# A change to a kernel

A Trainium2 kernel in raw Bass. Each change is traced through the code before it is run; then its result is given, and at the end why.

## The inputs

From the reference program:

~~~python
kernel_name = 'mk_conv_attn_hybrid_d2_conv_nhwc128_r4_824e5c'
~~~

The reference program's inputs, by name, type and shape:

~~~text
x: float32 [16, 16, 16, 32]
L0_conv_w_qkv: float32 [32, 384]
L0_conv_w_out: float32 [128, 32]
L0_conv_b_out: float32 [32]
L0_conv_g_ln: float32 [32]
L0_conv_b_ln: float32 [32]
L1_attn_Wq: float32 [32, 32]
L1_attn_Wk: float32 [32, 32]
L1_attn_Wv: float32 [32, 32]
L1_ffn_W: float32 [32, 32]
L1_ffn_V: float32 [32, 32]
L1_ffn_gamma: float32 [32]
L1_ffn_beta: float32 [32]
~~~

## The kernel

This version passes the check below. Parts that the changes do not touch are left out, as marked.

~~~python
from contextlib import ExitStack
import numpy as np
import concourse.bass as bass
from concourse import mybir
ALU = mybir.AluOpType
ACT = mybir.ActivationFunctionType
F32 = mybir.dt.float32
BF16 = mybir.dt.bfloat16
I32 = mybir.dt.int32
AX_X = mybir.AxisListType.X
P = 128
def conv_attn_rnn(nc, x, w_qkv, w_out, b_out, g_ln, b_ln, w_q, w_k, w_v, w_ffn, v_ffn, gamma, beta, out):
    B, HH, WW, C = x.shape
    T = HH * WW
    G = P // C
    R = B // G
    HALVES = T // P
    HEADS = w_out.shape[0] // C
    TW = HALVES * P
    TB = G * HALVES
    ATTN_SCALE = float(C) ** -0.5
    MASKED = -1e30
    EPS = 1e-5
    assert (P, G, R, HALVES, HEADS) == (128, 4, 4, 2, 4)
    STRIDE = 4
    CHUNKS = T // STRIDE
    WARM = 12
    LEAD = -(-WARM // STRIDE)
    STEPS = WARM + STRIDE
    CHAINS = 2
    RPC = R // CHAINS
    KEEP = {"inputs": 6, "input 1": 1, "input 2": 2, "value weights": 2,
            "queries 0": 2, "queries 1": 1, "keys 0": 2, "keys 1": 1,
            "projection 1": 3, "weights 0": 3, "turn 2": 3, "projection 2": 2,
            "second turns": 15, "second turn": 3, "batch statistics": 4, "scan": 9}
    AGREE = 2.0 ** -20
    with ExitStack() as ctx:
        def sb(name, shape, dt=F32):
            return ctx.enter_context(nc.sbuf_tensor(name, shape, dt))
        def sem(name):
            return ctx.enter_context(nc.semaphore(name))
        bank = [ctx.enter_context(nc.psum_tensor(f"bank{i}", [P, 512], F32)) for i in range(8)]
        x_tok = sb("x_tok", [P, HALVES, R, G, C])
        wqk4 = sb("wqk4", [P, 2 * P])
# ... lines 45 to 59 left out
        small_bd = sb("small_bd", [P, 5, G, C])
        wvT_bd = sb("wvT_bd", [P, P])
        wT_bd = sb("wT_bd", [P, P])
        vT_bd = sb("vT_bd", [P, P])
        score_bd = sb("score_bd", [P, P])
        table_in = sb("table_in", [P, 1])
        idle_b = sb("idle_b", [P, 512], BF16)
        ident = sb("ident", [P, P])
        ident_b = sb("ident_b", [P, P], BF16)
        rep_id = sb("rep_id", [C, G, C])
        negid_b = sb("negid_b", [P, P], BF16)
        blockmask = sb("blockmask", [P, HEADS, C])
        groupavg = sb("groupavg", [P, G, C])
        ones_f = sb("ones_f", [P, 1])
        halfneg = sb("halfneg", [P, 8])
        sel32 = sb("sel32", [P, 8, P], BF16)
        sel4 = sb("sel4", [P, G, P], BF16)
        sel8 = sb("sel8", [P, 8, P], BF16)
        mask_ts = sb("mask_ts", [P, P], BF16)
# ... lines 79 to 91 left out
        eqk = sb("eqk", [P, R, G, 512])
# ... lines 93 to 117 left out
        psum_r = sb("psum_r", [P, R, G * HALVES])
        attn = sb("attn", [P, R, G * HALVES, C])
        t2 = sb("t2", [P, R, G * HALVES, C])
        tn2T = sb("tn2T", [P, R, TW])
        wxT = sb("wxT", [P, R, TW])
        bn_stats = sb("bn_stats", [P, R, 6])
        bn_mv = sb("bn_mv", [P, 2])
        bn_sc = sb("bn_sc", [P, 8])
        wxn = sb("wxn", [P, STRIDE, R, CHUNKS])
        ys = sb("ys", [P, R, CHUNKS, STRIDE])
        warm = sb("warm", [P, WARM, R, CHUNKS])
        out_tok = sb("out_tok", [P, R, G, HALVES, C])
        diff = sb("diff", [P, R, CHUNKS - 1])
        worst = sb("worst", [P, 2])
        again = sb("again", [1, 1], I32)
        state = sb("state", [P, R, STRIDE])
        s_x = [sem(f"s_x{r}") for r in range(R)]
        s_wraw = sem("s_wraw")
        s_wsmall = sem("s_wsmall")
        s_rep = sem("s_rep")
        s_wqk4 = sem("s_wqk4")
# ... lines 139 to 173 left out
        s_sqin = [sem(f"s_sqin{n}") for n in range(3)]
# ... lines 175 to 195 left out
        s_attn = sem("s_attn")
# ... lines 197 to 201 left out
        s_bnin = sem("s_bnin")
        s_bnsc = sem("s_bnsc")
        s_bnp = sem("s_bnp")
        s_bnve = sem("s_bnve")
        s_bnrs = sem("s_bnrs")
        s_wxn = sem("s_wxn")
        s_pre = [sem(f"s_pre{c}") for c in range(CHAINS)]
        s_y = [sem(f"s_y{c}") for c in range(CHAINS)]
        s_yT = sem("s_yT")
        s_fin = sem("s_fin")
        s_stored = sem("s_stored")
        s_worst = sem("s_worst")
        s_votes = sem("s_votes")
        s_flag = sem("s_flag")
        s_mm = sem("s_mm")
        s_state = sem("s_state")
        s_kept = sem("s_kept")
        def place(s):
            at = (s - WARM) // STRIDE
            return (s - WARM) % STRIDE, at, max(0, -at)
        def step_by_step(engine):
            engine.wait_ge(s_flag, 1)
            return engine.If(engine.value_load(again[0:1, 0:1], min_val=0, max_val=P) > 0)
        xbank = [bank[4], bank[5], bank[6], bank[5]]
        assert R == 4
        tbank = [bank[4], bank[5], bank[5], bank[5]]
        vbank = [bank[7], bank[7], bank[7], bank[5]]
        wbank = [bank[4], bank[4], bank[4], bank[7]]
        def neg_banks(r):
            return (bank[7], bank[7]) if r == 0 else (bank[5], bank[5])
        block = ctx.enter_context(nc.Block())
        @block.sync
        def _(sp):
            def load(r):
                for h in range(HALVES):
                    sp.dma_start(x_tok[:, h, r],
                                 x.rearrange("b (h q) w c -> h (q w) b c", h=HALVES)[h, :, G * r:G * (r + 1)])\
                        .then_inc(s_x[r], 16)
            load(0)
            sp.dma_start(w_raw[:, 0:3 * P], w_qkv).then_inc(s_wraw, 16)
            load(1)
            load(2)
            sp.dma_start(wout_sb[:], w_out).then_inc(s_wout, 16)
            sp.dma_start(brow[C:C + 1, :], b_out.rearrange("(a c) -> a c", a=1)).then_inc(s_wout, 16)
            load(3)
            sp.dma_start(gln_bc[:], g_ln.partition_broadcast(P)).then_inc(s_lnp, 16)
            sp.dma_start(bln_bc[:], b_ln.partition_broadcast(P)).then_inc(s_lnp, 16)
            for n, w in enumerate((w_q, w_k, w_v, w_ffn, v_ffn)):
                sp.dma_start(w_raw[:, 3 * P + n * C:3 * P + (n + 1) * C], w).then_inc(s_wsmall, 16)
            for n, w in enumerate((gamma, beta)):
                at = 3 * P + 5 * C + n
                sp.dma_start(w_raw[:, at:at + 1], w.rearrange("(c a) -> c a", a=1)).then_inc(s_wsmall, 16)
            def store(time):
                for r in range(R):
                    sp.wait_ge(s_fin, time * R + r + 1)
                    sp.dma_start(out.rearrange("b (h q) w c -> (q w) (b h) c", h=HALVES)[:, TB * r:TB * (r + 1)],
                                 out_tok[:, r].rearrange("p g h c -> p (g h) c")).then_inc(s_stored, 16)
            store(0)
            with step_by_step(sp):
                store(1)
                sp.wait_ge(s_stored, 2 * 16 * R)
            sp.wait_ge(s_stored, 16 * R)
        @block.gpsimd
        def _(pool):
            count = [0]
            def link(ins):
                count[0] += 1
                ins.then_inc(s_pool, 1)
                pool.wait_ge(s_pool, count[0])
            def select(t, op, fill, base, pattern, mult=1):
                return pool.affine_select(out=t, in_=t, compare_op=op, fill=fill, base=base,
                                          pattern=pattern, channel_multiplier=mult)
            link(pool.memset(ident[:], 0.0))
            select(ident[:], ALU.not_equal, 1.0, 0, [[-1, P]]).then_inc(s_ident, 1)
            link(pool.memset(rep_id[:], 0.0))
            select(rep_id[:], ALU.not_equal, 1.0, 0, [[0, G], [-1, C]]).then_inc(s_ident, 1)
            link(pool.memset(halfneg[:], -0.5))
            link(pool.memset(sel32[:], 0.0))
            def gn(r):
                pool.wait_ge(s_gnve, r + 1)
                pool.tensor_tensor(gn_rs[:, r:r + 1], gn_ve[:, r:r + 1], halfneg[:, 0:1], ALU.pow).then_inc(s_gnrs, 1)
            def gn_cast(r):
                pool.wait_ge(s_xnT, r + 1)
                pool.tensor_copy(xnT_b[:, r], xnT[:, r]).then_inc(s_xnTb, 1)
# ... lines 286 to 288 left out
            link(pool.memset(sel4[:], 0.0))
            select(sel4[:], ALU.not_equal, 1.0, 0, [[-1, G], [0, P]]).then_inc(s_const, 1)
            gn(2)
            gn_cast(1)
            link(pool.memset(blockmask[:], 1.0))
            link(select(blockmask[:], ALU.is_ge, 0.0, 0, [[-C, HEADS], [0, C]]))
            select(blockmask[:], ALU.is_ge, 0.0, C - 1, [[C, HEADS], [0, C]], -1).then_inc(s_const, 1)
            gn(3)
            gn_cast(2)
            gn_cast(3)
            pool.wait_ge(s_lnp, 32)
            for r in range(R):
                pool.wait_ge(s_x[r], 16 * HALVES)
                pool.tensor_tensor(xb[:, r].rearrange("p (h g) c -> p h g c", h=HALVES), x_tok[:, :, r],
                                   bln_bc[:, None, None, :].broadcast_to([P, HALVES, G, C]), ALU.add).then_inc(s_xb, 1)
            link(pool.memset(sel8[:], 0.0))
            link(select(sel8[:], ALU.not_equal, 1.0, 0, [[-1, 8], [0, P]]))
            link(pool.memset(mask_ts[:], 0.0))
            link(select(mask_ts[:], ALU.is_ge, MASKED, 0, [[-1, P]]))
            link(pool.memset(mask_st[:], 0.0))
            link(select(mask_st[:], ALU.is_ge, MASKED, 0, [[1, P]], -1))
            link(pool.memset(groupavg[:], 0.0))
            for g in range(G - 1):
                link(select(groupavg[:], ALU.not_equal, 1.0 / G, -C * g, [[0, G], [-1, C]]))
            select(groupavg[:], ALU.not_equal, 1.0 / G, -C * (G - 1), [[0, G], [-1, C]]).then_inc(s_const, 1)
            def heads(r):
                pool.wait_ge(s_z4, G * (r + 1))
                link(pool.tensor_tensor(z4[:, r, :, 0:2 * C], z4[:, r, :, 0:2 * C], z4[:, r, :, 2 * C:4 * C], ALU.add))
                pool.tensor_tensor(z[:, r], z4[:, r, :, 0:C], z4[:, r, :, C:2 * C], ALU.add).then_inc(s_z, 1)
                pool.wait_ge(s_z, r + 1)
                link(pool.tensor_tensor(zg[:, r], z[:, r], gln_bc[:, None, :].broadcast_to([P, 8, C]), ALU.mult))
            def power(n, r):
                pool.wait_ge(s_ve[n], r + 1)
                pool.tensor_tensor(ln_rs[:, n, r], ln_ve[:, n, r], halfneg[:], ALU.pow).then_inc(s_rs[n], 1)
                if n == 0:
                    pool.wait_ge(s_rs[0], r + 1)
                    link(pool.tensor_tensor(zg[:, r], zg[:, r],
                                            ln_rs[:, 0, r][:, :, None].broadcast_to([P, G * HALVES, C]), ALU.mult))
                    pool.tensor_tensor(t1[:, r], zg[:, r], xb[:, r], ALU.add).then_inc(s_t1, 1)
            heads(0)
            pool.wait_ge(s_xb, R)
# ... lines 330 to 336 left out
            heads(3)
            power(1, 2)
            power(0, 3)
            power(1, 3)
            for r in range(2):
                power(2, r)
            pool.wait_ge(s_bnve, 1)
            pool.tensor_tensor(bn_sc[:, 1:2], bn_sc[:, 0:1], halfneg[:, 0:1], ALU.pow).then_inc(s_bnrs, 1)
            pool.memset(state[:, :, 0:STRIDE - 1], 0.0).then_inc(s_kept, 1)
            with step_by_step(pool):
                with pool.Fori(0, CHUNKS) as j:
                    pool.wait_ge(s_state, (j + 1) * STRIDE + 1)
                    pool.tensor_copy(ys[:, :, bass.ds(j, 1), :], state[:, :, None, :]).then_inc(s_kept, 1)
        @block.scalar
        def _(act):
            def evac(dst, src, ready, n, done):
                act.wait_ge(ready, n)
                act.copy(dst, src).then_inc(done, 1)
            evac(wqk4[:], bank[0][:, 0:2 * P], s_rep, 1, s_wqk4)
            def xn1_out(r):
                evac(xn1[:, r, :, :, 0:C], xbank[r][:, 0:256].rearrange("p (h g c) -> p h g c", h=2, g=G),
                     s_xnk, r + 1, s_xn1)
            def exp_a(r):
                for g in range(G):
                    act.wait_ge(s_qk, r * G + g + 1)
                    act.activation(eqk[:, r, g], bank[g][:], ACT.Exp).then_inc(s_expA, 1)
            def square(n, src, r):
                act.wait_ge(s_sqin[n], r + 1)
                act.activation(sq[:, n % 2, r], src[:, r], ACT.Square).then_inc(s_sq[n], 1)
            def square_z(r):
                act.wait_ge(s_z, r + 1)
                act.activation(sq[:, 0, r], z[:, r], ACT.Square).then_inc(s_sq[0], 1)
            def gram_out(r):
                evac(gram[:, r], bank[4][0:C + 1, :], s_gram, r + 1, s_gramS)
            def turned(r):
                evac(tnT[:, r], tbank[r][:, 0:TW], s_T, r + 1, s_tnT)
                evac(tnT_b[:, r], tbank[r][:, 0:TW], s_T, r + 1, s_tnTb)
            def projected(r):
                evac(uT_b[:, r], bank[6][:, 0:TW], s_u, r + 1, s_uTb)
                evac(uT[:, r], bank[6][:, 0:TW], s_u, r + 1, s_uT)
                evac(v1[:, r, :, :, 0:C], bank[6][:, 256:512].rearrange("p (h g c) -> p h g c", h=2, g=G),
                     s_u, r + 1, s_v1)
            def values_out(r):
                evac(pvT[:, r], vbank[r][:].rearrange("p (b t) -> p b t", b=2), s_pv, 2 * (r + 1), s_pvT)
            def exp_b(r):
                for g in range(G):
                    act.wait_ge(s_st, r * G + g + 1)
                    act.activation(probsT[:, r, g], bank[g][:, 0:3 * P], ACT.Exp).then_inc(s_expB, 1)
            def turned_2(r):
                evac(tn2T[:, r], wbank[r][:, 0:TW], s_T2, r + 1, s_tn2T)
            def ffn_out(r):
                if r == R - 1:
                    act.wait_ge(s_bnst, R)
                evac(wxT[:, r], wbank[r][:, 0:TW], s_wx, r + 1, s_wxS)
            def deviation(r):
                act.wait_ge(s_ve[2], r + 1)
                act.activation(ln_sd[:, r], ln_ve[:, 2, r], ACT.Sqrt).then_inc(s_sd, 1)
            def square_1(r):
                square(1, tc[:, 0], r)
            def square_2(r):
                square(2, tc[:, 1], r)
# ... lines 398 to 443 left out
            turned_2(2)
            ffn_out(2)
            turned_2(3)
            ffn_out(3)
            act.activation(table_in[:], halfneg[:, 0:1], ACT.Sigmoid)
            for s in range(STEPS):
                m, at, j0 = place(s)
                for c in range(CHAINS):
                    rr = slice(c * RPC, (c + 1) * RPC)
                    dst = warm[:, s, rr, j0:] if s < WARM else ys[:, rr, :, s - WARM]
                    if s == 0:
                        if c == 0:
                            act.wait_ge(s_rows, 2)
                        act.wait_ge(s_bnsc, 1)
                        act.wait_ge(s_wxS, R)
                        act.activation(dst, wxT[:, rr].rearrange("p r (j m) -> p m r j", m=STRIDE)[:, m, :, 0:CHUNKS - j0],
                                       ACT.Sigmoid, bias=bn_sc[:, 6:7], scale=bn_sc[:, 4:5]).then_inc(s_y[c], 1)
                        continue
                    else:
                        act.wait_ge(s_pre[c], s)
                        src = bank[2 * c + s % 2][:, 0:RPC * CHUNKS].rearrange("p (r j) -> p r j", r=RPC)[:, :, j0:]
                    act.activation(dst, src, ACT.Sigmoid).then_inc(s_y[c], 1)
            with step_by_step(act):
                with act.Fori(0, CHUNKS) as j:
                    act.wait_ge(s_kept, j + 1)
                    for m in range(STRIDE):
                        act.wait_ge(s_mm, j * STRIDE + (m + 1))
                        act.activation(state[:, :, m], bank[m % 4][:, 0:R], ACT.Sigmoid).then_inc(s_state, 1)
        @block.vector
        def _(dve):
            count = [0]
            def link(ins):
                count[0] += 1
                ins.then_inc(s_dve, 1)
                dve.wait_ge(s_dve, count[0])
# ... lines 479 to 489 left out
            def gn_stats_of(r):
                dve.wait_ge(s_xT, r + 1)
                link(dve.bn_stats(gn_stats[:, r], xbank[r][:, 0:TW]))
                link(dve.bn_aggr(gn_mv[:, r], gn_stats[:, r]))
                dve.tensor_scalar(gn_ve[:, r:r + 1], gn_mv[:, r, 1:2], EPS, None, ALU.add).then_inc(s_gnve, 1)
            def gn_apply(r):
                dve.wait_ge(s_gnrs, r + 1)
                dve.tensor_scalar(xnT[:, r], xbank[r][:, 0:TW], gn_mv[:, r, 0:1], gn_rs[:, r:r + 1],
                                  ALU.subtract, ALU.mult).then_inc(s_xnT, 1)
            def weights_1():
                dve.wait_ge(s_const, 2)
# ... lines 501 to 507 left out
                dve.tensor_tensor(wout_bd[:], wout_c[:, None, :].broadcast_to([P, HEADS, C]), blockmask[:],
                                  ALU.mult).then_inc(s_wprep, 1)
                link(dve.tensor_reduce(bsum[C:C + 1, :], brow[C:C + 1, :], AX_X, ALU.add))
                link(dve.tensor_scalar(bsum[C:C + 1, :], bsum[C:C + 1, :], 1.0 / C, None, ALU.mult))
                dve.tensor_scalar(proj[C:C + 1, 0:C], brow[C:C + 1, :], bsum[C:C + 1, 0:1], None, ALU.subtract)
                dve.memset(proj[C:C + 1, P:P + 1], 1.0)
            def weights_2():
                dve.wait_ge(s_wpe, 1)
                dve.tensor_copy(wv_t[:], bank[7][:, 0:C]).then_inc(s_wev, 1)
            def weights_3():
                dve.wait_ge(s_wpe, 2)
                dve.tensor_copy(proj[0:C, 0:P], bank[7][0:C, 0:P]).then_inc(s_wev, 1)
            def weights_4():
                dve.wait_ge(s_small4, 1)
                dve.tensor_tensor(small_bd[:], small4[:, 0:5 * C].rearrange("p (n c) -> p n c", n=5)[:, :, None, :]
                                  .broadcast_to([P, 5, G, C]), blockmask[:, None].broadcast_to([P, 5, G, C]),
                                  ALU.mult).then_inc(s_wprep, 1)
            def weights_5():
                dve.wait_ge(s_wpe, 3)
                dve.tensor_scalar(score_bd[:], bank[7][:, 0:P], ATTN_SCALE, None, ALU.mult)
                dve.tensor_copy(wvT_bd[:], bank[7][:, P:2 * P])
                dve.tensor_copy(wT_bd[:], bank[7][:, 2 * P:3 * P])
                dve.tensor_copy(vT_bd[:], bank[7][:, 3 * P:4 * P]).then_inc(s_wev, 1)
                dve.memset(v1[:, :, :, :, C + 1:], 0.0)
                dve.memset(v1[:, :, :, :, C:C + 1], 1.0)
                dve.memset(warm[:, :, :, 0:LEAD], 0.0).then_inc(s_rows, 1)
            def max_a(r):
                for g in range(G):
                    dve.wait_ge(s_maxA, r * G + g + 1)
                    dve.tensor_reduce(qmax_b[:, r, :, g, :],
                                      bank[g][:, 0:256].rearrange("p (h e d) -> p h e d", h=2, d=C), AX_X, ALU.max)
                    dve.tensor_reduce(kmax_b[:, r, g:g + 1], bank[g][:, 256:512], AX_X, ALU.max).then_inc(s_redA, 1)
            def shift_a(r):
                dve.wait_ge(s_negA, r + 1)
                dve.tensor_copy(qshift[0:32, r], neg_banks(r)[0][0:32, 384:])
                dve.tensor_copy(kshift[0:G, r], neg_banks(r)[1][0:G, 256:384]).then_inc(s_shA, 1)
            def contexts(r):
                m = [bank[5 + half][:, 0:272].rearrange("p (g n) -> p g n", g=2) for half in range(2)]
                for half in range(2):
                    dve.wait_ge(s_ctx, 2 * r + half + 1)
                    ins = dve.reciprocal(ksum_r[:, r, 2 * half:2 * half + 2], m[half][:, :, P])
                link(ins)
# ... lines 550 to 555 left out
            def heads(r, gs):
                for g in gs:
                    dve.wait_ge(s_out, r * G + g + 1)
                    o = bank[(7, 4)[g % 2]][:, 0:264].rearrange("p (h n) -> p h n", h=2)
                    rq = qsum_r[:, r, g].rearrange("p (h e) -> p h e", h=2)
                    link(dve.reciprocal(rq, o[:, :, P:P + HEADS]))
                    dve.tensor_tensor(z4[:, r].rearrange("p (h g) (e c) -> p g h e c", h=2, e=HEADS)[:, g],
                                      o[:, :, 0:P].rearrange("p h (e c) -> p h e c", e=HEADS),
                                      rq[:, :, :, None].broadcast_to([P, 2, HEADS, C]), ALU.mult).then_inc(s_z4, 1)
            def bc(t):
                return t[:, :, None].broadcast_to([P, G * HALVES, C])
            def variance(n, r):
                dve.wait_ge(s_sq[n], r + 1)
                link(dve.tensor_reduce(ln_sum[:, n, r], sq[:, n % 2, r], AX_X, ALU.add))
                dve.tensor_scalar(ln_ve[:, n, r], ln_sum[:, n, r], 1.0 / C, EPS, ALU.mult, ALU.add).then_inc(s_ve[n], 1)
            def center(n, src, r):
                link(dve.tensor_reduce(ln_mean[:, n, r], src[:, r], AX_X, ALU.add))
                link(dve.tensor_scalar(ln_mean[:, n, r], ln_mean[:, n, r], 1.0 / C, None, ALU.mult))
                dve.tensor_tensor(tc[:, n - 1, r], src[:, r], bc(ln_mean[:, n, r]), ALU.subtract).then_inc(s_sqin[n], 1)
            def normalize(n, r):
                if n == 2 and r >= 2:
                    dve.wait_ge(s_sd, r - 1)
                    link(dve.reciprocal(ln_rs[:, n, r], ln_sd[:, r]))
                else:
                    dve.wait_ge(s_rs[n], r + 1)
                dve.tensor_tensor(tn[:, n - 1, r].rearrange("p h g c -> p (h g) c"), tc[:, n - 1, r],
                                  bc(ln_rs[:, n, r]), ALU.mult).then_inc(s_tn[n - 1], 1)
            def gain(r):
                dve.wait_ge(s_t1, r + 1)
                center(1, t1, r)
            def max_b(r):
                for g in range(G):
                    dve.wait_ge(s_maxB, r * G + g + 1)
                    dve.tensor_reduce(smax_b[:, r, 0, g:g + 1], bank[g][:, 0:P], AX_X, ALU.max)
                    dve.tensor_reduce(smax_b[:, r, 1, g:g + 1], bank[g][:, P:3 * P], AX_X, ALU.max).then_inc(s_redB, 1)
            def shift_b(r):
                dve.wait_ge(s_negB, r + 1)
                dve.tensor_copy(sshift[0:8, r], bank[5][0:8, 0:P]).then_inc(s_shB, 1)
            def attend(r):
                dve.wait_ge(s_pvk, r + 1)
                pv = vbank[r][:].rearrange("p (k n) -> p k n", n=2 * C)
                link(dve.reciprocal(psum_r[:, r], pv[:, :, C]))
                dve.tensor_tensor(attn[:, r], pv[:, :, 0:C], bc(psum_r[:, r]), ALU.mult).then_inc(s_attn, 1)
            def add_attention(r):
                dve.wait_ge(s_attn, r + 1)
                link(dve.tensor_tensor(t2[:, r], attn[:, r], t1[:, r], ALU.add))
                center(2, t2, r)
            def wx_stats(r):
                dve.wait_ge(s_wx if r == R - 1 else s_wxS, r + 1)
                dve.bn_stats(bn_stats[:, r], wbank[r][:, 0:TW] if r == R - 1 else wxT[:, r]).then_inc(s_bnst, 1)
            gn_stats_of(0)
            dve.wait_ge(s_wqk4, 1)
# ... lines 608 to 688 left out
            wx_stats(1)
            normalize(2, 3)
            wx_stats(2)
            wx_stats(3)
            dve.wait_ge(s_bnst, R)
            link(dve.bn_aggr(bn_mv[:], bn_stats[:].rearrange("p r n -> p (r n)")))
            dve.scalar_tensor_tensor(out=bn_mv[:, 1:2], in0=bn_mv[:, 0:1], scalar=bn_mv[:, 0:1], in1=bn_mv[:, 1:2],
                                     op0=ALU.mult, op1=ALU.add).then_inc(s_bnin, 1)
            dve.wait_ge(s_bnp, 1)
            dve.tensor_scalar(bn_sc[:, 2:3], bank[6][:, 0:1], -1.0, None, ALU.mult)
            link(dve.tensor_scalar(bn_sc[:, 3:4], bank[6][:, 1:2], EPS, None, ALU.add))
            dve.scalar_tensor_tensor(out=bn_sc[:, 0:1], in0=bank[6][:, 0:1], scalar=bn_sc[:, 2:3],
                                     in1=bn_sc[:, 3:4], op0=ALU.mult, op1=ALU.add).then_inc(s_bnve, 1)
            dve.wait_ge(s_bnrs, 1)
            link(dve.tensor_tensor(bn_sc[:, 4:5], bn_sc[:, 1:2], gam4, ALU.mult))
            dve.scalar_tensor_tensor(out=bn_sc[:, 6:7], in0=bn_sc[:, 4:5], scalar=bn_sc[:, 2:3], in1=bet4,
                                     op0=ALU.mult, op1=ALU.add).then_inc(s_bnsc, 1)
            dve.wait_ge(s_bnsc, 1)
            dve.wait_ge(s_wxS, R)
            for s in range(1, STRIDE + 1):
                m = place(s)[0]
                dve.tensor_scalar(wxn[:, m], wxT[:].rearrange("p r (j m) -> p m r j", m=STRIDE)[:, m],
                                  bn_sc[:, 4:5], bn_sc[:, 6:7], ALU.mult, ALU.add).then_inc(s_wxn, 1)
            def residual(time):
                for r in range(R):
                    dve.wait_ge(s_yT, time * R + r + 1)
                    dve.tensor_tensor(
                        out_tok[:, r].rearrange("p g h c -> p h g c"),
                        bank[4 + r][:, 0:TW].rearrange("p (h g c) -> p h g c", h=HALVES, g=G),
                        t2[:, r].rearrange("p (h g) c -> p h g c", h=HALVES), ALU.add).then_inc(s_fin, 1)
            dve.memset(state[:, :, STRIDE - 1:], 0.0).then_inc(s_state, 1)
            residual(0)
            link(dve.tensor_tensor(diff[:], warm[:, WARM - 1, :, 1:], ys[:, :, 0:CHUNKS - 1, STRIDE - 1], ALU.subtract))
            link(dve.tensor_tensor(diff[:], diff[:], diff[:], ALU.mult))
            link(dve.tensor_reduce(worst[:, 0:1], diff[:].rearrange("p r j -> p (r j)"), AX_X, ALU.max))
            dve.tensor_scalar(worst[:, 1:2], worst[:, 0:1], AGREE ** 2, None, ALU.is_gt).then_inc(s_worst, 1)
            dve.wait_ge(s_votes, 1)
            dve.tensor_copy(again[:], bank[0][0:1, 0:1]).then_inc(s_flag, 1)
            with step_by_step(dve):
                dve.wait_ge(s_stored, 16 * R)
                residual(1)
        @block.tensor
        def _(pe):
            def rows(t, g):
                return t[C * g:C * (g + 1)]
            def keep_awake(place_of_wait, at=7):
                for _ in range(KEEP[place_of_wait]):
                    pe.matmul(bank[at][:], idle_b[:, 0:P], idle_b[:], start=True, stop=True)
            rep = rep_id[:].rearrange("p g c -> p (g c)")
            def x_in(r):
                pe.wait_ge(s_x[r], 16 * HALVES)
                if r == 3:
                    pe.wait_ge(s_xn1, 2)
                for h in range(HALVES):
                    ins = pe.transpose(xbank[r][:, h * P:(h + 1) * P], x_tok[:, h, r].rearrange("p g c -> p (g c)"),
                                       ident[:])
                ins.then_inc(s_xT, 1)
            def x_back(r):
                pe.wait_ge(s_xnT, r + 1)
                for h in range(HALVES):
                    ins = pe.transpose(xbank[r][:, h * P:(h + 1) * P], xnT[:, r, h * P:(h + 1) * P], ident[:])
                ins.then_inc(s_xnk, 1)
            def value_weights():
                pe.transpose(bank[7][:, 0:C], w_raw[:, 2 * P:3 * P], ident[0:C, 0:C]).then_inc(s_wpe, 1)
            def projection():
                pe.wait_ge(s_wev, 1)
                pe.wait_ge(s_wprep, 1)
                pe.matmul(bank[7][0:C, 0:P], wv_t[:], wout_bd[:].rearrange("p h c -> p (h c)"),
                          start=True, stop=True).then_inc(s_wpe, 1)
            def small_rows():
                pe.wait_ge(s_wsmall, 16 * 7)
                pe.wait_ge(s_wev, 2)
                pe.matmul(bank[7][:, 0:5 * C + 2], rep, w_raw[:, 3 * P:], start=True, stop=True).then_inc(s_rep, 1)
            def small_blocks():
                pe.wait_ge(s_wprep, 2)
                bd = [small_bd[:, n].rearrange("p g c -> p (g c)") for n in range(5)]
                pe.matmul(bank[7][:, 0:P], bd[0], bd[1], start=True, stop=True)
                for n in range(3):
                    ins = pe.transpose(bank[7][:, (n + 1) * P:(n + 2) * P], bd[2 + n], ident[:])
                ins.then_inc(s_wpe, 1)
            def max_a(r):
# ... lines 770 to 778 left out
                for g in range(G):
                    pe.matmul(bank[g][:, 256:512], rows(wqk4_b, g)[:, P:2 * P], rows(xnT_b, g)[:, r, :],
                              start=True, stop=True).then_inc(s_maxA, 1)
            def neg_a(r):
                if r == 0:
                    pe.wait_ge(s_wev, 1)
                if r == 1:
                    pe.wait_ge(s_xn1, R)
                pe.wait_ge(s_redA, G * (r + 1))
                pe.matmul(neg_banks(r)[0][0:32, 384:], qmax_b[:, r].rearrange("p h g e -> p (h g e)"), negid_b[:],
                          start=True, stop=True)
                pe.matmul(neg_banks(r)[1][0:G, 256:384], kmax_b[:, r], negid_b[:], start=True, stop=True).then_inc(s_negA, 1)
            def queries(r):
                for g in range(G):
                    if r == 0 and g % 2 == 0:
                        pe.wait_ge(s_xn1, 1)
                        keep_awake("queries 0", at=4)
                    if r == 1 and g % 2 == 0:
                        pe.wait_ge(s_xn1, 3)
                        keep_awake("queries 1", at=6)
                    pe.wait_ge(s_redA, r * G + g + 1)
                    pe.matmul(bank[g][:, 0:256], rows(wqk4, g)[:, 0:P], rows(xnT, g)[:, r, :],
                              start=True, stop=True)
            def keys(r, h):
                if r + h <= 1:
                    keep_awake(f"keys {r}", at=(4, 6)[r])
                for g in range(G):
                    pe.matmul(bank[g][:, 256 + h * P:256 + (h + 1) * P], rows(xnT, g)[:, r, h * P:(h + 1) * P],
                              rows(wqk4, g)[:, P:2 * P], start=False, stop=True, skip_group_check=True)
# ... lines 808 to 832 left out
            def contexts(r):
                pe.wait_ge(s_gramS, r + 1)
                if r == 0:
                    pe.wait_ge(s_wev, 2)
                for g in range(G):
                    ins = pe.matmul(bank[5 + g // 2][:, 136 * (g % 2):136 * (g % 2) + P + 1],
                                    gram[:, r, g * P:(g + 1) * P], proj[:], start=True, stop=True)
                    if g % 2:
                        ins.then_inc(s_ctx, 1)
            def outs(r, gs):
                if r == 0 and gs and gs[0] == 0:
                    pe.wait_ge(s_wev, 3)
                for g in gs:
# ... lines 846 to 853 left out
                    ins.then_inc(s_out, 1)
            def turn(r):
                if r == 0:
                    pe.wait_ge(s_z4, 2 * G)
# ... lines 858 to 897 left out
            def neg_b(r):
                pe.wait_ge(s_redB, G * (r + 1))
                if r:
                    pe.wait_ge(s_tnTb, r + 1)
                pe.matmul(bank[5][0:8, 0:P], smax_b[:, r].rearrange("p h g -> p (h g)"), negid_b[:],
                          start=True, stop=True).then_inc(s_negB, 1)
            def scores(r, ks):
                if ks == 0:
                    pe.wait_ge(s_uT, r + 1)
                for g in range(G):
                    pe.wait_ge(s_redB, r * G + g + 1)
                    pe.matmul(bank[g][:, 256 * ks:256 * ks + TW - ks * P], rows(tnT, g)[:, r, ks * P:(ks + 1) * P],
                              rows(uT, g)[:, r, ks * P:TW], start=(ks == 0), stop=True,
                              skip_group_check=(ks == 1))
            def masks(r):
                for g in range(G):
                    for ks in range(HALVES):
                        pe.matmul(bank[g][:, 256 * ks:256 * ks + P], ident_b[:], mask_st[:],
                                  start=False, stop=True, skip_group_check=True)
            def shifts_b(r):
                pe.wait_ge(s_shB, r + 1)
                for g in range(G):
                    for ks in range(HALVES):
                        for qs in range(ks, HALVES):
                            at = 256 * ks + (qs - ks) * P
                            ins = pe.matmul(bank[g][:, at:at + P], sel8[:, qs * G + g, :], sshift[:, r],
                                            start=False, stop=True, skip_group_check=True)
                    ins.then_inc(s_st, 1)
            def values(r, b):
                if r == 0:
                    pe.wait_ge(s_z4, G * R)
                elif r < 3:
                    pe.wait_ge(s_attn, r)
                else:
                    pe.wait_ge(s_shB, R)
# ... lines 933 to 940 left out
            def values_back(r):
                pe.wait_ge(s_pvT, r + 1)
                for h in range(HALVES):
                    for b in range(2):
                        ins = pe.transpose(vbank[r][:, (2 * h + b) * P:(2 * h + b + 1) * P],
                                           pvT[:, r, b, h * P:(h + 1) * P], ident[:])
                ins.then_inc(s_pvk, 1)
            def turn_2(r):
                pe.wait_ge(s_tn[1], r + 1)
                if r == 3:
                    pe.wait_ge(s_attn, 3)
                elif r:
                    pe.wait_ge(s_wxS, r)
                for h in range(HALVES):
                    ins = pe.transpose(wbank[r][:, h * P:(h + 1) * P], tn[:, 1, r, h].rearrange("p g c -> p (g c)"),
                                       ident[:])
                ins.then_inc(s_T2, 1)
            def ffn(r):
                pe.wait_ge(s_tn2T, r + 1)
                pe.matmul(wbank[r][:, 0:TW], wT_bd[:], tn2T[:, r], start=True, stop=True).then_inc(s_wx, 1)
            pe.wait_ge(s_idle, 1)
            keep_awake("inputs")
            pe.wait_ge(s_ident, 2)
            x_in(0)
            pe.wait_ge(s_wraw, 16)
            pe.matmul(bank[0][:, 0:2 * P], rep, w_raw[:, 0:2 * P], start=True, stop=True).then_inc(s_rep, 1)
            x_in(1)
            keep_awake("input 1")
# ... lines 969 to 1022 left out
            for r in range(R):
# ... lines 1024 to 1050 left out
                if r + 1 < R:
# ... lines 1052 to 1056 left out
                        keep_awake("turn 2", at=7)
                    if r + 2 < R:
                        turn(r + 2)
                    masks(r + 1)
                    shifts_b(r + 1)
            values(3, 1)
            turn_2(1)
            values_back(3)
            ffn(1)
            keep_awake("second turns", at=3)
            for r in range(2, R):
                turn_2(r)
                keep_awake("second turn", at=3)
                ffn(r)
            keep_awake("batch statistics", at=3)
            pe.wait_ge(s_bnin, 1)
            pe.matmul(bank[6][:, 0:2], groupavg[:].rearrange("p g c -> p (g c)"), bn_mv[:],
                      start=True, stop=True).then_inc(s_bnp, 1)
            keep_awake("scan", at=3)
            def part(c, s):
                return bank[2 * c + s % 2][:, 0:RPC * CHUNKS].rearrange("p (r j) -> p r j", r=RPC)
            def inputs(c, s):
                m, at, j0 = place(s)
                if s >= 3:
                    pe.wait_ge(s_y[c], s - 1)
                if s <= STRIDE:
                    pe.wait_ge(s_wxn, s)
                pe.matmul(part(c, s)[:, :, j0:], ident[:], wxn[:, m, c * RPC:(c + 1) * RPC, j0 + at:CHUNKS + at],
                          start=True, stop=False)
            for c in range(CHAINS):
                inputs(c, 1)
            for s in range(1, STEPS):
                j0 = place(s)[2]
                for c in range(CHAINS):
                    rr = slice(c * RPC, (c + 1) * RPC)
                    src = warm[:, s - 1, rr, j0:] if s <= WARM else ys[:, rr, :, s - 1 - WARM]
                    pe.wait_ge(s_y[c], s)
                    pe.matmul(part(c, s)[:, :, j0:], vT_bd[:], src, start=False, stop=True).then_inc(s_pre[c], 1)
                    if s + 1 < STEPS:
                        inputs(c, s + 1)
            def back(time):
                for r in range(R):
                    if time:
                        pe.wait_ge(s_fin, R)
                    else:
                        pe.wait_ge(s_y[r // RPC], STEPS)
                    for h in range(HALVES):
                        js = slice(h * CHUNKS // 2, (h + 1) * CHUNKS // 2)
                        ins = pe.transpose(bank[4 + r][:, h * P:(h + 1) * P],
                                           ys[:, r, js].rearrange("p j m -> p (j m)"), ident[:])
                    ins.then_inc(s_yT, 1)
            back(0)
            pe.wait_ge(s_worst, 1)
            pe.matmul(bank[0][0:1, 0:1], worst[:, 1:2], ones_f[:], start=True, stop=True).then_inc(s_votes, 1)
            with step_by_step(pe):
                with pe.Fori(0, CHUNKS) as j:
                    for m in range(STRIDE):
                        pe.matmul(bank[m % 4][:, 0:R], ident[:], wxn[:, m, :, bass.ds(j, 1)], start=True, stop=False)
                        pe.wait_ge(s_state, j * STRIDE + (m + 1))
                        pe.matmul(bank[m % 4][:, 0:R], vT_bd[:], state[:, :, (m + STRIDE - 1) % STRIDE],
                                  start=False, stop=True).then_inc(s_mm, 1)
                pe.wait_ge(s_kept, CHUNKS + 1)
                back(1)
_INS = ["x", "L0_conv_w_qkv", "L0_conv_w_out", "L0_conv_b_out", "L0_conv_g_ln", "L0_conv_b_ln", "L1_attn_Wq",
        "L1_attn_Wk", "L1_attn_Wv", "L1_ffn_W", "L1_ffn_V", "L1_ffn_gamma", "L1_ffn_beta"]
def kernel(**inputs):
# ... lines 1123 to 1126 left out
    for name in _INS:
        a = np.ascontiguousarray(inputs[name])
        arrays[f"in_{name}_dram"] = a
        args.append(nc.dram_tensor(f"in_{name}_dram", a.shape, mybir.dt.from_np(a.dtype), kind="ExternalInput").ap())
    shape = np.asarray(inputs["x"]).shape
    args.append(nc.dram_tensor("out_0_dram", shape, F32, kind="ExternalOutput").ap())
# ... lines 1133 to 1136 left out
~~~

## The check

Each version is built for the chip and then run in the instruction-level simulator with its race detector on. The run must end, and the outputs must be finite and agree with the reference within bounds. A version can fail by a data race, a semaphore race, a deadlock, NaN or inf, wrong values, a read of memory that it has not written, or a refusal by the build. The simulator fills memory that was never written with NaN and refuses most reads of bytes that still belong to an earlier tile.

## Change 1, to the kernel above

~~~diff
--- before.py
+++ after.py
@@ -32,7 +32,7 @@
     KEEP = {"inputs": 6, "input 1": 1, "input 2": 2, "value weights": 2,
             "queries 0": 2, "queries 1": 1, "keys 0": 2, "keys 1": 1,
             "projection 1": 3, "weights 0": 3, "turn 2": 3, "projection 2": 2,
-            "second turns": 15, "second turn": 3, "batch statistics": 4, "scan": 9}
+            "second turns": 2, "second turn": 1, "batch statistics": 1, "scan": 2}
     AGREE = 2.0 ** -20
     with ExitStack() as ctx:
         def sb(name, shape, dt=F32):
@@ -66,6 +66,7 @@
         idle_b = sb("idle_b", [P, 512], BF16)
         ident = sb("ident", [P, P])
         ident_b = sb("ident_b", [P, P], BF16)
+        perm = sb("perm", [P, STRIDE, P // STRIDE])
         rep_id = sb("rep_id", [C, G, C])
         negid_b = sb("negid_b", [P, P], BF16)
         blockmask = sb("blockmask", [P, HEADS, C])
@@ -124,9 +125,10 @@
         bn_mv = sb("bn_mv", [P, 2])
         bn_sc = sb("bn_sc", [P, 8])
         wxn = sb("wxn", [P, STRIDE, R, CHUNKS])
-        ys = sb("ys", [P, R, CHUNKS, STRIDE])
-        warm = sb("warm", [P, WARM, R, CHUNKS])
-        out_tok = sb("out_tok", [P, R, G, HALVES, C])
+        ys = sb("ys", [P, STRIDE, R, CHUNKS])
+        warm = sb("warm", [P, WARM, R, CHUNKS + LEAD])
+        resid = eqk[:, 0, 0:CHAINS, :].rearrange("p n (m g c) -> p n m g c", m=STRIDE, g=G)
+        out_tok = sb("out_tok", [P, CHAINS, G, STRIDE, C])
         diff = sb("diff", [P, R, CHUNKS - 1])
         worst = sb("worst", [P, 2])
         again = sb("again", [1, 1], I32)
@@ -208,6 +210,8 @@
         s_pre = [sem(f"s_pre{c}") for c in range(CHAINS)]
         s_y = [sem(f"s_y{c}") for c in range(CHAINS)]
         s_yT = sem("s_yT")
+        s_res = sem("s_res")
+        s_diff = sem("s_diff")
         s_fin = sem("s_fin")
         s_stored = sem("s_stored")
         s_worst = sem("s_worst")
@@ -227,6 +231,9 @@
         tbank = [bank[4], bank[5], bank[5], bank[5]]
         vbank = [bank[7], bank[7], bank[7], bank[5]]
         wbank = [bank[4], bank[4], bank[4], bank[7]]
+        rbank = [bank[6], bank[5]]
+        ybank = [bank[4], bank[7]]
+        zbank = [bank[0], bank[2]]
         def neg_banks(r):
             return (bank[7], bank[7]) if r == 0 else (bank[5], bank[5])
         block = ctx.enter_context(nc.Block())
@@ -252,10 +259,13 @@
                 at = 3 * P + 5 * C + n
                 sp.dma_start(w_raw[:, at:at + 1], w.rearrange("(c a) -> c a", a=1)).then_inc(s_wsmall, 16)
             def store(time):
-                for r in range(R):
-                    sp.wait_ge(s_fin, time * R + r + 1)
-                    sp.dma_start(out.rearrange("b (h q) w c -> (q w) (b h) c", h=HALVES)[:, TB * r:TB * (r + 1)],
-                                 out_tok[:, r].rearrange("p g h c -> p (g h) c")).then_inc(s_stored, 16)
+                for c in range(CHAINS):
+                    sp.wait_ge(s_fin, time * CHAINS + c + 1)
+                    for half in range(RPC):
+                        r = c * RPC + half
+                        sp.dma_start(out.rearrange("b q (j m) c -> (q j) b (m c)", m=STRIDE)[:, G * r:G * (r + 1)],
+                                     out_tok[half * CHUNKS:(half + 1) * CHUNKS, c].rearrange("p g m c -> p g (m c)"))\
+                            .then_inc(s_stored, 16)
             store(0)
             with step_by_step(sp):
                 store(1)
@@ -301,6 +311,8 @@
                 pool.wait_ge(s_x[r], 16 * HALVES)
                 pool.tensor_tensor(xb[:, r].rearrange("p (h g) c -> p h g c", h=HALVES), x_tok[:, :, r],
                                    bln_bc[:, None, None, :].broadcast_to([P, HALVES, G, C]), ALU.add).then_inc(s_xb, 1)
+            link(pool.memset(perm[:], 0.0))
+            link(select(perm[:], ALU.not_equal, 1.0, 0, [[-1, STRIDE], [-STRIDE, P // STRIDE]]))
             link(pool.memset(sel8[:], 0.0))
             link(select(sel8[:], ALU.not_equal, 1.0, 0, [[-1, 8], [0, P]]))
             link(pool.memset(mask_ts[:], 0.0))
@@ -343,10 +355,16 @@
             pool.wait_ge(s_bnve, 1)
             pool.tensor_tensor(bn_sc[:, 1:2], bn_sc[:, 0:1], halfneg[:, 0:1], ALU.pow).then_inc(s_bnrs, 1)
             pool.memset(state[:, :, 0:STRIDE - 1], 0.0).then_inc(s_kept, 1)
+            for c in range(CHAINS):
+                rr = slice(c * RPC, (c + 1) * RPC)
+                pool.wait_ge(s_y[c], STEPS)
+                pool.tensor_tensor(diff[:, rr], warm[:, WARM - 1, rr, 1:CHUNKS], ys[:, STRIDE - 1, rr, 0:CHUNKS - 1],
+                                   ALU.subtract).then_inc(s_diff, 1)
             with step_by_step(pool):
                 with pool.Fori(0, CHUNKS) as j:
                     pool.wait_ge(s_state, (j + 1) * STRIDE + 1)
-                    pool.tensor_copy(ys[:, :, bass.ds(j, 1), :], state[:, :, None, :]).then_inc(s_kept, 1)
+                    pool.tensor_copy(ys[:, :, :, bass.ds(j, 1)],
+                                     state[:].rearrange("p r m -> p m r")[:, :, :, None]).then_inc(s_kept, 1)
         @block.scalar
         def _(act):
             def evac(dst, src, ready, n, done):
@@ -450,13 +468,14 @@
                 m, at, j0 = place(s)
                 for c in range(CHAINS):
                     rr = slice(c * RPC, (c + 1) * RPC)
-                    dst = warm[:, s, rr, j0:] if s < WARM else ys[:, rr, :, s - WARM]
+                    dst = warm[:, s, rr, j0:CHUNKS] if s < WARM else ys[:, s - WARM, rr, :]
                     if s == 0:
                         if c == 0:
                             act.wait_ge(s_rows, 2)
                         act.wait_ge(s_bnsc, 1)
                         act.wait_ge(s_wxS, R)
-                        act.activation(dst, wxT[:, rr].rearrange("p r (j m) -> p m r j", m=STRIDE)[:, m, :, 0:CHUNKS - j0],
+                        act.activation(warm[:, 0, rr, j0:j0 + CHUNKS].rearrange("p r (h j) -> p r h j", h=HALVES),
+                                       wxT[:, rr].rearrange("p r (h m j) -> p m r h j", h=HALVES, m=STRIDE)[:, m],
                                        ACT.Sigmoid, bias=bn_sc[:, 6:7], scale=bn_sc[:, 4:5]).then_inc(s_y[c], 1)
                         continue
                     else:
@@ -695,9 +714,9 @@
             dve.scalar_tensor_tensor(out=bn_mv[:, 1:2], in0=bn_mv[:, 0:1], scalar=bn_mv[:, 0:1], in1=bn_mv[:, 1:2],
                                      op0=ALU.mult, op1=ALU.add).then_inc(s_bnin, 1)
             dve.wait_ge(s_bnp, 1)
-            dve.tensor_scalar(bn_sc[:, 2:3], bank[6][:, 0:1], -1.0, None, ALU.mult)
-            link(dve.tensor_scalar(bn_sc[:, 3:4], bank[6][:, 1:2], EPS, None, ALU.add))
-            dve.scalar_tensor_tensor(out=bn_sc[:, 0:1], in0=bank[6][:, 0:1], scalar=bn_sc[:, 2:3],
+            dve.tensor_scalar(bn_sc[:, 2:3], bank[4][:, 0:1], -1.0, None, ALU.mult)
+            link(dve.tensor_scalar(bn_sc[:, 3:4], bank[4][:, 1:2], EPS, None, ALU.add))
+            dve.scalar_tensor_tensor(out=bn_sc[:, 0:1], in0=bank[4][:, 0:1], scalar=bn_sc[:, 2:3],
                                      in1=bn_sc[:, 3:4], op0=ALU.mult, op1=ALU.add).then_inc(s_bnve, 1)
             dve.wait_ge(s_bnrs, 1)
             link(dve.tensor_tensor(bn_sc[:, 4:5], bn_sc[:, 1:2], gam4, ALU.mult))
@@ -707,26 +726,34 @@
             dve.wait_ge(s_wxS, R)
             for s in range(1, STRIDE + 1):
                 m = place(s)[0]
-                dve.tensor_scalar(wxn[:, m], wxT[:].rearrange("p r (j m) -> p m r j", m=STRIDE)[:, m],
+                dve.tensor_scalar(wxn[:, m].rearrange("p r (h j) -> p r h j", h=HALVES),
+                                  wxT[:].rearrange("p r (h m j) -> p m r h j", h=HALVES, m=STRIDE)[:, m],
                                   bn_sc[:, 4:5], bn_sc[:, 6:7], ALU.mult, ALU.add).then_inc(s_wxn, 1)
-            def residual(time):
-                for r in range(R):
-                    dve.wait_ge(s_yT, time * R + r + 1)
-                    dve.tensor_tensor(
-                        out_tok[:, r].rearrange("p g h c -> p h g c"),
-                        bank[4 + r][:, 0:TW].rearrange("p (h g c) -> p h g c", h=HALVES, g=G),
-                        t2[:, r].rearrange("p (h g) c -> p h g c", h=HALVES), ALU.add).then_inc(s_fin, 1)
+            for c in range(CHAINS):
+                dve.wait_ge(s_res, RPC * (c + 1))
+                dve.tensor_copy(resid[:, c].rearrange("p m g c -> p (m g c)"), rbank[c][:])
+            def residual(time, c, ms, at):
+                dve.wait_ge(s_yT, 2 * CHAINS * time + at)
+                yt = ybank[c] if ms.start == 0 else zbank[c]
+                return dve.tensor_tensor(out_tok[:, c, :, ms].rearrange("p g m c -> p m g c"),
+                                         yt[:, ms.start * P:ms.stop * P].rearrange("p (m g c) -> p m g c", g=G, c=C),
+                                         resid[:, c, ms], ALU.add)
+            def residuals(time):
+                for c in range(CHAINS):
+                    residual(time, c, slice(0, STRIDE - 1), c + 1)
+                for c in range(CHAINS):
+                    residual(time, c, slice(STRIDE - 1, STRIDE), CHAINS + c + 1).then_inc(s_fin, 1)
             dve.memset(state[:, :, STRIDE - 1:], 0.0).then_inc(s_state, 1)
-            residual(0)
-            link(dve.tensor_tensor(diff[:], warm[:, WARM - 1, :, 1:], ys[:, :, 0:CHUNKS - 1, STRIDE - 1], ALU.subtract))
+            residuals(0)
+            dve.wait_ge(s_diff, CHAINS)
             link(dve.tensor_tensor(diff[:], diff[:], diff[:], ALU.mult))
             link(dve.tensor_reduce(worst[:, 0:1], diff[:].rearrange("p r j -> p (r j)"), AX_X, ALU.max))
             dve.tensor_scalar(worst[:, 1:2], worst[:, 0:1], AGREE ** 2, None, ALU.is_gt).then_inc(s_worst, 1)
             dve.wait_ge(s_votes, 1)
-            dve.tensor_copy(again[:], bank[0][0:1, 0:1]).then_inc(s_flag, 1)
+            dve.tensor_copy(again[:], bank[1][0:1, 0:1]).then_inc(s_flag, 1)
             with step_by_step(dve):
                 dve.wait_ge(s_stored, 16 * R)
-                residual(1)
+                residuals(1)
         @block.tensor
         def _(pe):
             def rows(t, g):
@@ -953,8 +980,16 @@
                     pe.wait_ge(s_wxS, r)
                 for h in range(HALVES):
                     ins = pe.transpose(wbank[r][:, h * P:(h + 1) * P], tn[:, 1, r, h].rearrange("p g c -> p (g c)"),
-                                       ident[:])
+                                       perm[:].rearrange("p m j -> p (m j)"))
                 ins.then_inc(s_T2, 1)
+            def rest(r):
+                pe.wait_ge(s_sqin[2], r + 1)
+                for m in range(STRIDE):
+                    for h in range(HALVES):
+                        at = (r % RPC) * CHUNKS + h * (CHUNKS // 2)
+                        ins = pe.matmul(rbank[r // RPC][at:at + CHUNKS // 2, m * P:(m + 1) * P], perm[:, m, :],
+                                        t2[:, r, h * G:(h + 1) * G].rearrange("p g c -> p (g c)"), start=True, stop=True)
+                ins.then_inc(s_res, 1)
             def ffn(r):
                 pe.wait_ge(s_tn2T, r + 1)
                 pe.matmul(wbank[r][:, 0:TW], wT_bd[:], tn2T[:, r], start=True, stop=True).then_inc(s_wx, 1)
@@ -1063,15 +1098,22 @@
             turn_2(1)
             values_back(3)
             ffn(1)
+            rest(0)
+            rest(1)
             keep_awake("second turns", at=3)
-            for r in range(2, R):
-                turn_2(r)
-                keep_awake("second turn", at=3)
-                ffn(r)
+            turn_2(2)
+            keep_awake("second turn", at=3)
+            ffn(2)
+            pe.wait_ge(s_attn, R)
+            rest(2)
+            turn_2(3)
+            keep_awake("second turn", at=3)
+            ffn(3)
             keep_awake("batch statistics", at=3)
             pe.wait_ge(s_bnin, 1)
-            pe.matmul(bank[6][:, 0:2], groupavg[:].rearrange("p g c -> p (g c)"), bn_mv[:],
+            pe.matmul(bank[4][:, 0:2], groupavg[:].rearrange("p g c -> p (g c)"), bn_mv[:],
                       start=True, stop=True).then_inc(s_bnp, 1)
+            rest(3)
             keep_awake("scan", at=3)
             def part(c, s):
                 return bank[2 * c + s % 2][:, 0:RPC * CHUNKS].rearrange("p (r j) -> p r j", r=RPC)
@@ -1083,31 +1125,41 @@
                     pe.wait_ge(s_wxn, s)
                 pe.matmul(part(c, s)[:, :, j0:], ident[:], wxn[:, m, c * RPC:(c + 1) * RPC, j0 + at:CHUNKS + at],
                           start=True, stop=False)
+            def back_of(c, m, to):
+                return pe.transpose(to[:, m * P:(m + 1) * P],
+                                    ys[:, m, c * RPC:(c + 1) * RPC].rearrange("p r j -> p (r j)"), ident[:])
+            def early_back(c, time):
+                if time:
+                    pe.wait_ge(s_fin, CHAINS)
+                else:
+                    pe.wait_ge(s_y[c], STEPS - 1)
+                for m in range(STRIDE - 1):
+                    ins = back_of(c, m, ybank[c])
+                ins.then_inc(s_yT, 1)
+            def back(time):
+                if time:
+                    for c in range(CHAINS):
+                        early_back(c, time)
+                for c in range(CHAINS):
+                    if not time:
+                        pe.wait_ge(s_y[c], STEPS)
+                    back_of(c, STRIDE - 1, zbank[c]).then_inc(s_yT, 1)
             for c in range(CHAINS):
                 inputs(c, 1)
             for s in range(1, STEPS):
                 j0 = place(s)[2]
                 for c in range(CHAINS):
                     rr = slice(c * RPC, (c + 1) * RPC)
-                    src = warm[:, s - 1, rr, j0:] if s <= WARM else ys[:, rr, :, s - 1 - WARM]
+                    src = warm[:, s - 1, rr, j0:CHUNKS] if s <= WARM else ys[:, s - 1 - WARM, rr, :]
                     pe.wait_ge(s_y[c], s)
                     pe.matmul(part(c, s)[:, :, j0:], vT_bd[:], src, start=False, stop=True).then_inc(s_pre[c], 1)
                     if s + 1 < STEPS:
                         inputs(c, s + 1)
-            def back(time):
-                for r in range(R):
-                    if time:
-                        pe.wait_ge(s_fin, R)
                     else:
-                        pe.wait_ge(s_y[r // RPC], STEPS)
-                    for h in range(HALVES):
-                        js = slice(h * CHUNKS // 2, (h + 1) * CHUNKS // 2)
-                        ins = pe.transpose(bank[4 + r][:, h * P:(h + 1) * P],
-                                           ys[:, r, js].rearrange("p j m -> p (j m)"), ident[:])
-                    ins.then_inc(s_yT, 1)
+                        early_back(c, 0)
             back(0)
             pe.wait_ge(s_worst, 1)
-            pe.matmul(bank[0][0:1, 0:1], worst[:, 1:2], ones_f[:], start=True, stop=True).then_inc(s_votes, 1)
+            pe.matmul(bank[1][0:1, 0:1], worst[:, 1:2], ones_f[:], start=True, stop=True).then_inc(s_votes, 1)
             with step_by_step(pe):
                 with pe.Fori(0, CHUNKS) as j:
                     for m in range(STRIDE):
~~~

### Trace

1. Hunks in order.
 - KEEP: fewer filler matmuls in the last four places.
 - `perm` [128,4,32] added. `ys` becomes [P,4,R,64] and `warm` rows grow to 67. `resid` is a view of `eqk[:, 0, 0:2]`. `out_tok` becomes [P,2,4,4,32].
 - `s_res`, `s_diff`, `rbank` (6,5), `ybank` (4,7) and `zbank` (0,2) added.
 - SP: four stores, two per chain. Pool: builds `perm`, computes `diff`, and changes the fallback copy into `ys`.
 - ACT: step 0 writes 64 columns from a permuted `wxT`.
 - DVE: batch statistics read bank 4, `wxn` is regrouped, `resid` is copied, residuals are split, and the vote is read from bank 1.
 - PE: `turn_2` uses `perm`; `rest` is new; the statistics matmul goes to bank 4; `early_back` and `back` are rewritten; the vote goes to bank 1.

2. `perm`: the select value is p - m - 4j, so a 1 stands where p = 4j+m. By out = in.T @ matrix, column 32m+j of the turned tile holds token 4j+m, which matches `(h m j)` in the readers. Is it written before `turn_2(0)`? Both pool writes are linked. The later `power(2, r)` on Pool feeds `s_rs[2]`, `normalize` waits on it, and its `s_tn[1]` is what `turn_2` waits on. That chain closes the question.

3. Does step 0 fit? `place(0)` gives m=0, at=-3, j0=3, so columns 3..66 of a 67-wide row are written. Consumers read `j0:CHUNKS`, up to column 63. At s=4, j0 is 2 and column 2 of `warm[:, 3]` comes from the memset guarded by `s_rows`. At s=11, columns 1..63 are written, exactly those that `diff` reads. In bounds.

4. `rest(r)`: the outputs are 32 partitions at `(r % 2)*64 + h*32`, that is 0, 32, 64 and 96, which are legal column tiles. Columns m*128 to m*128+127 fit the bank. Partition 64*half+32h+j holds token 128h+4j+m. The transpose of `ys[:, m, 2 rows]` places the same chunk on the same partition. Each matmul opens and closes its own group, so clearing the bank's bits damages no accumulation.

5. Are banks 6 and 5 free?
 - Bank 6 last held `uT` and `v1` for r=3. The values they feed were evacuated on ACT before `s_pvT` reached 4, which `values_back(3)` waited for.
 - Bank 5 is `vbank[3]`. `pe.wait_ge(s_attn, R)` follows `attend(3)`'s reads of it.
 - `s_sqin[2]` at r+1 follows the linked write of `t2`.
 - `s_res` goes 1, 2, 3, 4, and DVE waits for 2 and 4, so no rest matmul still writes the bank being copied.

6. Could the new PE waits stall? `rest(1)` needs `add_attention(1)`, fed by value work already issued. `rest(2)` needs `attend(3)`, fed by `values_back(3)`, also earlier. The printed DVE tail puts `normalize(2, 3)`, which depends on attention 3, before `wx_stats(2)`. No cycle appears in the printed lines. The left-out DVE order is not guessed at.

7. Bank 4 for statistics: `s_bnin` requires `s_bnst` at 4, whose `wx_stats(2)` waited for `s_wxS` at 3, after ACT left bank 4. The later `early_back(0, 0)` follows `s_bnsc` through the sigmoid chain, so DVE has read the statistics. Closed. Bank 7 for `ybank[1]` was last read for `ffn_out(3)`, and step 0 waits `s_wxS` at 4.

8. Scan end, s=15: the parts use banks 1 and 3. `early_back` reads `ys` m=0..2, written at s=12..14 and covered by `s_y` at 15. `back` waits 16 before m=3. `zbank` is banks 0 and 2, last read at s=14. The vote in bank 1 follows both waits for 16. `s_yT` runs 1, 2 early, then 3, 4; the residual waits are 1, 2, 3, 4, and 5 to 8 in the fallback. Counts agree.

9. `diff` on Pool: all operands are in SBUF, and `s_y[c]` at 16 covers both. DVE waits `s_diff` at 2, which needs both increments. The Pool fallback rewrites `ys` only after `s_flag`.

10. Stores: (q j) is 64 rows, matching 64 partitions, and (m c) is 128 elements. Four DMAs give 64 increments, matching `16 * R`. `s_fin` sits on the m=3 part, later on DVE than the m=0..2 parts. Growth of SBUF is about 1 KiB per partition.

11. `resid` is written by `dve.tensor_copy(resid[:, c].rearrange("p m g c -> p (m g c)"), rbank[c][:])`, with neither `link` nor `then_inc`. Overwriting old `eqk` is safe, since `s_res` follows PE's reads of it in `grams`, `outs` and `values`, the last of which waited for ACT's `s_expB`. The first read is `resid[:, c, ms]` in `residual(0, ...)`, on the same engine. What orders that read after the copy?
 - The only wait between is `dve.wait_ge(s_yT, ...)`. PE signals it after `s_y`, which ACT raises from `s_pre`.
 - PE's DVE inputs on that path are `s_wxn` up to 4 and earlier ones, all raised before the copies.
 - The `state` memset increments `s_state`, but nothing waits on it before the residual.
 So no completion signal from the copies, or from any later DVE instruction, reaches DVE before the read.

12. Does queue order close it? The Trainium skill's VectorE page says the drain does not make a same-engine read-after-write safe and that AWS's compiler treats one as needing a semaphore. It also reports that one intervening DVE op removed the staleness in its measurement. For chain 0, the second copy and the memset intervene; for chain 1, the memset and a residual do. On silicon the values may therefore be right.

13. The passing code treats this as an ordering it must state. ACT waits `s_wxS` at 4 for its own `wxT`, although the `table_in` activation intervenes, and Pool waits `s_xb` for its own writes after `heads(0)`. The DVE chains all use `link` or a self-wait. A detector that orders by completion would see the copy's write and the residual's read as unordered.

14. Weighing: values, banks, counts and bounds traced clean, and no hang appeared. The one gap is `resid`, copied and read on DVE with no wait on the copy's completion, on every schedule. The likely result is a reported data race; a pass remains possible if the detector accepts queue order with intervening instructions.

Verdict before the run: it fails with a data race (chance of passing: 30 in 100).

### Result

The version failed with a data race.

~~~text
RaceCondition: Single-core race (core 0)
READ(eqk) without proper synchronization with prior op WRITE(eqk) which is DVE instruction #267, but this READ is only synchronized with DVE instructions through #266.
Prior Instruction I-1054 : DVE TensorCopy wait:S[s_res]>=2 out=[dt.float32@eqk_set:[[8192, 128], [1, 512]]] in=[dt.float32@bank6_set:[[512, 128], [1, 512]]] 
Current Instruction I-1059 : DVE TensorTensor wait:S[s_yT]>=1 out=[dt.float32@out_tok_set:[[1024, 128], [32, 3], [128, 4], [1, 32]]] in=[dt.float32@bank4_set:[[512, 128], [1, 384]], dt.float32@eqk_set:[[8192, 128], [1, 384]]] op=AluOpType.add 
Prior Instruction Traceback:
  File
~~~

## Trying a fix

Step 11 found it: WRITE(eqk) #267, I-1054 with s_res>=2, is chain 0's `resid` copy, and I-1059 with s_yT>=1 is the first residual. The copies need a completion wait on DVE; `link` supplies it, for chain 1's copy too. The traceback is cut.

~~~diff
--- before.py
+++ after.py
@@ -732,5 +732,5 @@
             for c in range(CHAINS):
                 dve.wait_ge(s_res, RPC * (c + 1))
-                dve.tensor_copy(resid[:, c].rearrange("p m g c -> p (m g c)"), rbank[c][:])
+                link(dve.tensor_copy(resid[:, c].rearrange("p m g c -> p (m g c)"), rbank[c][:]))
             def residual(time, c, ms, at):
                 dve.wait_ge(s_yT, 2 * CHAINS * time + at)
~~~

Each copy now raises `s_dve` and DVE waits for that count, so every later residual read follows both writes of `eqk`. The counter in `link` stays in step, and the wait needs only the copy itself, so it adds no cycle. No space is added. What remains is a second fault that the first report hid, in the stores, the votes or the left-out lines; the printed counts and banks there agree, so a pass is likely. Chance of passing: 88 in 100.

The patched version passed the check.

The run confirms that a completion wait on the `resid` copies satisfies the check and that the check finds no second fault; the patched version was not run on a chip. The patch cures the fault. It gives up the overlap of chain 0's copy with the wait and copy for chain 1. The code shows another place: one wait on the second copy's completion before `residuals(0)`; no run tested it.

## Why change 1 failed

The rule comes from the message: a DVE read of bytes that an earlier DVE instruction wrote must be ordered after that write's completion. Queue order alone is not accepted. Before the change the residual added `t2`, whose write in `add_attention` was linked, so no unsignalled DVE write stood behind the read.

On a chip, the VectorE page says the drain does not make a same-engine read-after-write safe, but that one intervening DVE op removed the measured staleness. The second copy and the memset lie between this pair, so a chip may well have read the right values, but the measurement was not of this pair and is no guarantee; the page says that AWS's compiler treats such a read as needing a semaphore. No chip run of this kernel is shown (not run).

The trace in hindsight. Step 11 decided it. Steps 12 and 13 weighed silicon against a completion-ordered detector; the message settles that queue order with intervening instructions is not accepted.

Recounted: 64 store increments, 1088 bytes of growth, `s_yT` waits 1 to 4 and then 5 to 8, and banks 1 and 3 at s=15. Step 11's "The only wait between is `dve.wait_ge(s_yT, ...)`" is false: it misses `dve.wait_ge(s_res, RPC * (c + 1))` at 4, which stands between the chain 0 copy and its read. PE raises that count in `rest(3)` from DVE work done before the copies, so step 11's conclusion holds.

Step 6 left the unseen DVE order open, and the patched version's pass settles that no stall occurs there. Step 13's "The DVE chains all use `link` or a self-wait" reaches over left-out lines such as part of `weights_1`, so it rests partly on code not printed.

To carry over. When a change adds a DVE write whose result a later DVE instruction reads, find between the two an explicit drain, or a wait on that write's completion or on a later DVE compute instruction's. A wait on another engine's semaphore counts only if its chain includes a wait on such an increment.
